# A change to a kernel

A Trainium2 kernel in Tile. Each change is traced through the code before it is run; then its result is given, and at the end why.

## The inputs

From the reference program:

~~~python
kernel_name = 'mk_hybrid_d2_jaxref_r8_9a4760'
~~~

The reference program's inputs, by name, type and shape:

~~~text
L0_attn_a_x: float32 [2, 512, 512]
L0_attn_a_Wq_d: float32 [512, 12]
L0_attn_a_bq_d: float32 [12]
L0_attn_a_W_qk: float32 [12, 128]
L0_attn_a_b_qk: float32 [128]
L0_attn_a_Wkv_d: float32 [512, 4]
L0_attn_a_bkv_d: float32 [4]
L0_attn_a_Wv_u: float32 [4, 512]
L0_attn_a_bv_u: float32 [512]
L0_attn_a_Wo: float32 [512, 512]
L0_attn_a_bo: float32 [512]
L0_attn_b_Wq: float32 [4096, 512]
L0_attn_b_Wkr: float32 [512, 512]
L0_attn_b_Wdk: float32 [512, 512]
L0_attn_b_Wupk: float32 [512, 512]
L0_attn_b_Wupv: float32 [1024, 512]
L0_attn_b_Wo: float32 [512, 4096]
L0_ffn_weight: float32 [512, 512]
L0_ffn_bias: float32 [512]
L0_ffn_lora_A: float32 [3, 16, 512]
L0_ffn_lora_B: float32 [3, 512, 16]
L0_ffn_lora_start_indices: int32 [4]
L1_attn_a_wq_a: float32 [192, 512]
L1_attn_a_q_norm_w: float32 [192]
L1_attn_a_wq_b: float32 [6144, 192]
L1_attn_a_wkv_a: float32 [128, 512]
L1_attn_a_kv_norm_w: float32 [64]
L1_attn_a_wkv_b: float32 [8192, 64]
L1_attn_a_wo: float32 [512, 4096]
L1_attn_b_qkv_w: float32 [512, 1536]
L1_attn_b_qkv_b: float32 [1536]
L1_attn_b_out_w: float32 [512, 512]
L1_attn_b_out_b: float32 [512]
L1_ffn_W_base: float32 [512, 512]
L1_ffn_b_base: float32 [512]
L1_ffn_W_router: float32 [8, 512]
L1_ffn_A: float32 [8, 16, 512]
L1_ffn_B: float32 [8, 512, 16]
~~~

## The kernel

This version passes the check below. Parts that the changes do not touch are left out, as marked.

~~~python
from contextlib import ExitStack
import numpy as np
import concourse.bass as bass
import concourse.tile as tile
from concourse import mybir
from concourse._compat import with_exitstack
from concourse.masks import make_identity
F32 = mybir.dt.float32
I32 = mybir.dt.int32
AF = mybir.ActivationFunctionType
ALU = mybir.AluOpType
AX = mybir.AxisListType
B, S, D = 2, 512, 512
P = 128
NT = S // P
KC = D // P
NTILES = B * NT
H = 32
class Block:
    def __init__(self, ctx, tc, x, out):
        nc = self.nc = tc.nc
        self.tc = tc
        self.out = out
        pool = lambda name, bufs, **kw: ctx.enter_context(tc.tile_pool(name=name, bufs=bufs, **kw))
# ... lines 25 to 27 left out
        self.small = pool("small", 6)
        self.psum = pool("psum", 2, space=bass.MemoryType.PSUM)
        self.turns = 0
        self.x = []
        for t in range(NTILES):
            xt = self.const.tile([P, D], F32, tag=f"x{t}", name=f"x{t}")
            nc.sync.dma_start(out=xt, in_=x[t])
            self.x.append(xt)
        self.room = self.const.tile([P, 4 * KC * S], F32, tag="room", name="room")
        parts = self.room.rearrange("p (n c s) -> p n c s", n=4, c=KC)
        self.xT = [parts[:, b] for b in range(B)]
        self.spare = [parts[:, 2 + i] for i in range(2)]
        self.spare_turn = 0
        self.ident = self.const.tile([P, P], F32, tag="ident", name="ident")
        make_identity(nc, self.ident)
        self.mhalf = self.const.tile([P, 1], F32, tag="mhalf", name="mhalf")
        nc.gpsimd.memset(self.mhalf, -0.5)
        self.mask = self.const.tile([P, S], F32, tag="mask", name="mask")
        nc.gpsimd.memset(self.mask, 0.0)
        nc.gpsimd.affine_select(
            out=self.mask, in_=self.mask, compare_op=ALU.is_ge, fill=-1e30, base=S - P,
            pattern=[[-1, S]], channel_multiplier=1,
        )
        self.mask_back = self.const.tile([P, S], F32, tag="mask_back", name="mask_back")
        nc.gpsimd.memset(self.mask_back, 0.0)
        back = self.mask_back[:, S - P :]
        nc.gpsimd.affine_select(
            out=back, in_=back, compare_op=ALU.is_ge, fill=-1e30, base=0,
            pattern=[[1, P]], channel_multiplier=-1,
        )
    def load(self, src, shape, tag, bufs=None, dtype=F32, pool=None):
        t = (pool or self.w).tile(shape, dtype, tag=tag, name=tag, bufs=bufs)
        self.nc.sync.dma_start(out=t, in_=src)
        return t
    def load_row(self, src, width, tag, parts=P, dtype=F32, pool=None):
        t = (pool or self.w).tile([parts, width], dtype, tag=tag, name=tag, bufs=1)
        self.nc.sync.dma_start(out=t, in_=src.broadcast_to([parts, width]))
        return t
    def other(self):
        self.spare_turn ^= 1
        return self.spare[self.spare_turn]
    def bank(self, tag, bufs):
        return self.psum.tile([P, 512], F32, tag=tag, name=tag, bufs=bufs)
    def proj(self):
        return self.bank("pj", 2)
    def tr(self):
        return self.bank("tp", 2)
    def sc(self):
        return self.bank("sc", 3)
    def av(self):
        return self.bank("av", 1)
    def turn(self):
        self.turns = (self.turns + 1) % 8
        tag, bufs = (
            ("sc", 3), ("pj", 2), ("tp", 2), ("sc", 3), ("pj", 2), ("tp", 2), ("sc", 3), ("av", 1)
        )[self.turns]
        return self.bank(tag, bufs)
    def sm(self, width, tag, bufs=None):
        return self.small.tile([P, width], F32, tag=tag, name=tag, bufs=bufs)
    def chain(self, out, pairs):
        for i, (lhsT, rhs) in enumerate(pairs):
            last = self.nc.tensor.matmul(
                out, lhsT, rhs, start=(i == 0), stop=(i == len(pairs) - 1)
            )
        return last.ins
    def layernorm(self, t, bank=None, back=False):
        nc = self.nc
        stats = self.sm(6, "ln_stats")
        nc.vector.bn_stats(stats, self.x[t])
        mv = self.sm(2, "ln_mv")
        nc.vector.bn_aggr(mv, stats)
        rstd = self.inv_sqrt(mv[:, 1:2], 1.0, 1e-5)
        xn = self.work.tile([P, D], F32, tag="xn", name="xn")
        nc.vector.tensor_scalar(xn, self.x[t], mv[:, 0:1], rstd, ALU.subtract, ALU.mult)
        tp = (bank or self.tr)()
        for c in range(KC):
            nc.tensor.transpose(tp[:, bass.ts(c, P)], xn[:, bass.ts(c, P)], self.ident)
        rows = tp.rearrange("p (c q) -> p c q", c=KC)
        if back and t % 2:
            rows = rows[:, :, ::-1]
        nc.scalar.copy(self.xT[t // NT][:, :, bass.ts(t % NT, P)], rows)
    def inv_sqrt(self, v, scale, eps):
        ve = self.sm(1, "ve")
        self.nc.vector.tensor_scalar(ve, v, scale, eps, ALU.mult, ALU.add)
        r = self.sm(1, "rstd")
        self.nc.gpsimd.tensor_tensor(r, ve, self.mhalf, ALU.pow)
        return r
    def layernorm_all(self, back=False):
        for t in range(NTILES):
            self.layernorm(t, back=back)
    def add_bias(self, bias):
        for t in range(NTILES):
            self.nc.gpsimd.tensor_tensor(self.x[t], self.x[t], bias, ALU.add)
    def add_to_x(self, t, ps):
        self.nc.vector.tensor_tensor(self.x[t], ps, self.x[t], ALU.add)
    TRIANGLE = NT * (NT + 1) // 2 * P
    @staticmethod
    def of_tile(qt):
        lo = qt * (qt + 1) // 2 * P
        return slice(lo, lo + (qt + 1) * P)
    def softmax(self, qk, probs):
        nc = self.nc
        for qt in range(NT):
            kv = (qt + 1) * P
            ps = self.turn()
            lhsT, rhs = qk(qt, kv)
            nc.tensor.matmul(ps[:, :kv], lhsT, rhs, start=True, stop=True)
            nmax = self.sm(1, "nmax")
            nc.vector.tensor_tensor_reduce(
                out=ps[:, :kv],
                in0=ps[:, :kv],
                in1=(self.mask_back if qt % 2 else self.mask)[:, S - kv :],
                op0=ALU.add,
                op1=ALU.min,
                scale=-1.0,
                scalar=3e38,
                accum_out=nmax,
            )
            total = self.sm(1, "total")
            row = probs[:, self.of_tile(qt)]
            nc.scalar.activation(row, ps[:, :kv], AF.Exp, bias=nmax, scale=-1.0, accum_out=total)
            inv = self.sm(1, "inv")
            nc.vector.reciprocal(inv, total)
            nc.gpsimd.tensor_scalar(row, row, inv, 1.0, ALU.mult, ALU.mult)
    STEP = 3 * P
    WIDE = 3 * STEP + S
    def turned(self, probs, out, h):
        for qt in range(NT):
            kv = (qt + 1) * P
            at = h * self.WIDE + qt * self.STEP
            self.nc.vector.transpose(out[:, at : at + kv], probs[:, self.of_tile(qt)])
    def attend(self, banks, parts):
        first = lambda i, j: j // 4 + (i > j % 4 if j // 4 % 2 else i < j % 4)
        stop = [max(j for j in range(S // 32) if first(i, j) < NT) for i in range(4)]
        for j in range(S // 32):
            for rows, values, probs in parts:
                for i, bank in enumerate(banks):
                    q0 = first(i, j)
                    if q0 == NT:
                        continue
                    row = probs[32 * i : 32 * i + 32, q0 * self.STEP + 32 * j :]
                    rhs = bass.AP(
                        tensor=row.tensor,
                        offset=row.offset,
                        ap=[list(row.ap[0]), [self.WIDE, 4], [self.STEP, NT - q0], [1, 32]],
                    )
                    out = bank[rows].rearrange("p (h t q) -> p h t q", h=4, t=NT)
                    self.nc.tensor.matmul(
                        out[:, :, q0:],
                        values(i, j),
                        rhs,
                        start=(j == 0),
                        stop=(j == stop[i]),
                    )
    def gather(self, banks, out, copies):
        to = out.rearrange("p h (t i q) -> p i h t q", i=4, q=32)
        for i, bank in enumerate(banks):
            of = bank.rearrange("p (h t q) -> p h t q", h=4, t=NT)
            copies[i](to[:, i, :, 0::2], of[:, :, 0::2])
            copies[i](to[:, 3 - i, :, 1::2], of[:, :, 1::2, ::-1])
    def spread(self, v, out):
        blocks = out.rearrange("p (t r) d -> p t r d", r=4)
        for r in range(4):
            for i in range(4):
                self.nc.sync.dma_start(
                    out=blocks[32 * i : 32 * i + 32, :, r], in_=v[32 * r : 32 * r + 32]
                )
    @staticmethod
    def run_quartets(n, score, maxima, transposed, values, after, extra=()):
        due, extra = [], list(extra)
        for u in range(-1, n + 1):
            pieces = [due.pop(0)] if due else []
            for j in range(NT):
                for m, (kind, g) in enumerate(
# ... lines 202 to 224 left out
def attn_latent_small(k, a):
    nc, tc = k.nc, k.tc
    with ExitStack() as ctx:
        lp = ctx.enter_context(tc.tile_pool(name="a", bufs=2))
        one = lambda shape, tag: lp.tile(shape, F32, tag=tag, name=tag, bufs=1)
# ... lines 230 to 246 left out
        keys = [one([P, S], f"keys{b}") for b in range(B)]
# ... lines 248 to 253 left out
        def prepare(b):
            xT = k.xT[b]
            cq = one([P, S], "cq")
            def latents():
                ps = k.turn()
                k.chain(ps, [(wkvd[:, c], xT[:, c]) for c in range(KC)])
                nc.vector.tensor_scalar(keys[b], ps, bkvc, None, ALU.add)
            def queries():
                ps = k.turn()
                k.chain(ps, [(wqd[:, c], xT[:, c]) for c in range(KC)])
                nc.vector.tensor_scalar(cq, ps, bqd, None, ALU.add)
            def heads(half):
                for g in range(4):
                    t = 4 * half + g
# ... lines 268 to 278 left out
            def values():
                tp = k.turn()
                for t in range(NT):
                    nc.tensor.transpose(tp[:, bass.ts(t, P)], keys[b][:, bass.ts(t, P)], k.ident)
                part = tp.rearrange("p (t d) -> p t d", t=NT)[:, :, 0:5]
                for i in range(4):
                    nc.vector.tensor_copy(vals[b][:, :, i, 5 * i : 5 * i + 5], part)
            norms = [lambda t=t: k.layernorm(b * NT + t, k.turn) for t in range(NT)]
            return norms + [latents, queries, lambda: heads(0), lambda: heads(1), values]
        def fold():
            wv_diag = one([P, KC, H, 4], "wv_diag")
            nc.vector.tensor_tensor(
# ... lines 291 to 300 left out
        def fold_bias():
            bv_rep = one([P, KC, P], "wv_diag")
            nc.vector.tensor_copy(bv_rep, bvu.unsqueeze(2).broadcast_to([P, KC, P]))
            ps = k.turn()
            k.chain(ps, [(bv_rep[:, c], wo[:, c]) for c in range(KC)])
            bias = one([P, D], "bias_all")
            nc.vector.tensor_tensor(bias, ps, bo, ALU.add)
            k.add_bias(bias)
# ... lines 309 to 313 left out
        qm, probs, sums, ctxs = {}, {}, {}, {}
        rows = [slice(32 * g, 32 * g + 32) for g in range(4)]
        def score(u, qt, g):
            b, half, i = quartets[u]
            ps = k.turn()
# ... lines 319 to 329 left out
        def maxima(u):
            b, half, i = quartets[u]
            tp = k.turn()
            for qt in range(NT):
                nc.tensor.transpose(tp[:, bass.ts(qt, P)], nm[u % 2][:, qt], k.ident)
            t = lp.tile([P, S], F32, tag="qm", name="qm")
            nc.vector.tensor_tensor(t, tp, qs[b][:, 4 * half + i], ALU.add)
            qm[u] = t
        def transposed(u, kc, g):
            b, half, i = quartets[u]
            if (u, kc) not in probs:
# ... lines 341 to 343 left out
                else:
                    pool, tag, bufs = ((lp, "pT", 2), (k.w, "w8", 5))[n - 1]
                    probs[u, kc] = pool.tile([P, 4, S], F32, tag=tag, name="pt", bufs=bufs)
# ... lines 347 to 351 left out
        def values(u):
            b, half, i = quartets[u]
            acc = k.turn()
            for kc in range(NT):
                pt = probs.pop((u, kc))
                for g in range(4):
                    nc.tensor.matmul(
                        acc[rows[g]],
                        vals[b][:, kc, i],
                        pt[:, g],
                        start=(kc == 0),
                        stop=(kc == NT - 1),
                    )
            if i == 0:
                sums[b, half] = one([P, S], "raw")
                nc.scalar.copy(sums[b, half], acc)
            else:
                nc.vector.tensor_tensor(sums[b, half], acc, sums[b, half], ALU.add)
# ... lines 370 to 390 left out
        def flatten(u):
            b, half, i = quartets[u]
            if (half, i) != (1, 3):
                return
            view = ctxs[b].rearrange("p e (t g) i d -> p t e (g i d)", g=4)
            flat = one([P, NT, P], "flat")
            nc.gpsimd.tensor_copy(flat.rearrange("p t (e f) -> p t e f", e=2), view)
            ctxs[b] = flat
# ... lines 399 to 416 left out
def ffn_lora(k, a):
    nc, tc = k.nc, k.tc
    R = 48
    with ExitStack() as ctx:
        lp = ctx.enter_context(tc.tile_pool(name="f0", bufs=2))
# ... lines 422 to 424 left out
        bias = k.load_row(a["f0_bias"], D, "bias")
        starts = k.load_row(a["f0_starts"], 4, "f0_starts", dtype=I32)
        rows = k.load(a["c_lora"], [P, 4], "c_lora", 1)
        startf = lp.tile([P, 4], F32, tag="startf", name="startf")
        nc.vector.tensor_copy(startf, starts)
        c = lp.tile([P, 4], F32, tag="le", name="le")
        nc.vector.tensor_scalar(c, startf, rows[:, 3:4], None, ALU.is_le)
        r = lp.tile([P, 3], F32, tag="rank", name="rank")
        both = lp.tile([P, 2], F32, tag="both", name="both")
# ... lines 434 to 437 left out
        coef = lp.tile([P, 1], F32, tag="coef", name="coef")
        nc.vector.tensor_reduce(coef, r, AX.X, ALU.add)
        nc.vector.tensor_scalar(la, la, coef, None, ALU.mult)
        adapted = [k.w.tile([P, KC, D], F32, tag="w8", name="adapted", bufs=5) for b in range(B)]
# ... lines 442 to 459 left out
def attn_gqa(k, a):
    nc, tc = k.nc, k.tc
    G, J = 8, 4
    with ExitStack() as ctx:
        lp = ctx.enter_context(tc.tile_pool(name="b", bufs=2))
        one = lambda shape, tag: lp.tile(shape, F32, tag=tag, name=tag, bufs=1)
# ... lines 466 to 470 left out
        def load(g):
            return dict(
                wq=k.load(a["b_wq"][g], [P, KC, J * P], "w8", 5),
                wo=k.load(a["b_wo"][g], [P, J, D], "w8", 5),
                wk=k.load(a["b_wk"][g], [P, KC, P], "w3", 6),
                wupv=k.load(a["b_wupv"][g], [P, KC, P], "w3", 6),
            )
        w = {0: load(0)}
        k.layernorm_all(back=True)
        ckvT = []
        for b in range(B):
            ck = one([P, KC, S], f"ckvT{b}")
            for m in range(KC):
                ps = k.proj()
                k.chain(ps, [(wdk[:, c, bass.ts(m, P)], k.xT[b][:, c]) for c in range(KC)])
                nc.scalar.copy(ck[:, m], ps)
            ckvT.append(ck)
        def rope(ps, kind, out):
            cos, sin = tables["cos" + kind], tables["sin" + kind]
            t2 = k.work.tile([P, S], F32, tag="xn", name="t2")
            nc.vector.tensor_tensor(out, ps, cos, ALU.mult)
            nc.vector.tensor_tensor(t2[0:64], ps[64:128], sin[64:128], ALU.mult)
            nc.vector.tensor_tensor(t2[64:128], ps[0:64], sin[0:64], ALU.mult)
            nc.gpsimd.tensor_tensor(out, out, t2, ALU.add)
        keys, vals = {}, {}
        def prepare_keys(g, b):
            ps = k.turn()
            for c in range(KC):
                for n in range(4):
                    strip = slice(32 * n, 32 * n + 32)
                    src = ckvT[b] if n % 2 else k.xT[b]
                    nc.tensor.matmul(
# ... lines 503 to 508 left out
            kt = lp.tile([P, S], F32, tag="kT", name="kT", bufs=3)
            rope(ps, "k", kt)
            keys[g, b] = kt
        def prepare_values(g, b):
            ps = k.turn()
            for t in range(NT):
                k.chain(
                    ps[:, bass.ts(t, P)],
                    [(ckvT[b][:, c, bass.ts(t, P)], w[g]["wupv"][:, c]) for c in range(KC)],
                )
            vt = lp.tile([P, NT, P], F32, tag="v", name="v")
            nc.scalar.copy(vt.rearrange("p t d -> p (t d)"), ps)
            vals[g, b] = lp.tile([P, S // 32, P], F32, tag="vals", name="vals")
            k.spread(vt, vals[g, b])
        qs, ctxs = {}, {}
        turned = one([P, J * k.WIDE], "turned")
        def queries(u):
            g, b, j = u
            ps = k.turn()
            k.chain(ps, [(w[g]["wq"][:, c, bass.ts(j, P)], k.xT[b][:, c]) for c in range(KC)])
            q = qs[u] = lp.tile([P, S], F32, tag="q", name="q")
            rope(ps, "q", q)
        def softmax(u):
            g, b, j = u
            q = qs.pop(u)
            probs = k.other().rearrange("p t s -> p (t s)")
            k.softmax(lambda qt, kv: (q[:, bass.ts(qt, P)], keys[g, b][:, :kv]), probs)
            return probs
        def values(g, b):
            banks = [k.turn() for i in range(4)]
            v = vals[g, b]
            k.attend(banks, [(slice(0, P), lambda i, n: v[32 * i : 32 * i + 32, n], turned)])
            c = ctxs[g, b] = lp.tile([P, J, S], F32, tag="ctxT", name="ctxT", bufs=1)
            k.gather(banks, c, [nc.scalar.copy] * 4)
        def output(g, b, t):
            ps = k.turn()
            c = ctxs[g, b]
            k.chain(ps, [(c[:, i, bass.ts(t, P)], w[g]["wo"][:, i]) for i in range(J)])
            k.add_to_x(b * NT + t, ps)
        groups = [(g, b) for g in range(G) for b in range(B)]
        units = [(g, b, j) for g, b in groups for j in range(J)]
        def beside(m, j):
            before = groups[m - 1] if 0 < m <= len(groups) else None
            if before and j == 1:
                values(*before)
            if m < len(groups) and j == 2 and m + 1 < len(groups):
                prepare_keys(*groups[m + 1])
            if before and j == 2:
                output(*before, 0)
                output(*before, 1)
            if j == 3 and m + 1 < len(groups):
                prepare_values(*groups[m + 1])
            if before and j == 3:
                output(*before, 2)
            if m > 1 and j == 0:
                output(*groups[m - 2], 3)
            if m < len(groups) and groups[m][1] == 1 and j == 1 and groups[m][0] + 1 < G:
                w[groups[m][0] + 1] = load(groups[m][0] + 1)
        with tc.manual_schedule(engines={mybir.EngineType.PE}):
            prepare_keys(0, 0)
            queries(units[0])
            prepare_values(0, 0)
            probs = {}
            for n in range(len(units) + J + 1):
                if n + 1 < len(units):
                    queries(units[n + 1])
                if n < len(units):
                    probs[n] = softmax(units[n])
                beside(*divmod(n, J))
                if n - 1 in probs:
                    k.turned(probs.pop(n - 1), turned, (n - 1) % J)
def attn_mla(k, a):
    nc, tc = k.nc, k.tc
    G, J, E = 8, 4, 8
    QL, KL = 192, 64
    scale = float(1.0 / np.sqrt(np.float32(192)))
    with ExitStack() as ctx:
        lp = ctx.enter_context(tc.tile_pool(name="m", bufs=2))
        one = lambda shape, tag: lp.tile(shape, F32, tag=tag, name=tag, bufs=1)
        wa = k.load(a["m_wa"], [P, KC, QL + KL + 64], "w8", 5)
        cosq, sinq = one([P, S], "cosq"), one([P, S], "sinq")
        nc.sync.dma_start(out=cosq, in_=a["c_m_cosq"])
        nc.sync.dma_start(out=sinq, in_=a["c_m_sinq"])
        def load(g):
            w = dict(
                qn=k.load(a["m_wqn"][g], [P, J, QL], "w3", 6),
                wk=k.load(a["m_wk"][g], [P, J, KL], "w3", 6),
                wv=k.load(a["m_wv"][g], [P, J, KL], "w3", 6),
                wo=k.load(a["m_wo"][g], [P, J, D], "w8", 5),
                lat=lp.tile([P, J, KL], F32, tag="q_lat", name="q_lat", bufs=3),
                pe=lp.tile([P, J, 64], F32, tag="q_pe", name="q_pe", bufs=3),
                rest=lp.tile([P, J, 64], F32, tag="q_rest", name="q_rest", bufs=3),
            )
            nc.sync.dma_start(out=w["pe"], in_=a["m_wpe0"][g])
            nc.sync.dma_start(out=w["rest"][64:128], in_=a["m_wpe1"][g])
            return w
        lat0 = [one([P, S], f"lat0_{b}") for b in range(B)]
        lat1 = [one([P, S], f"lat1_{b}") for b in range(B)]
        kT = [one([P, S], f"kT{b}") for b in range(B)]
        vals = [one([P, S // 32, KL], f"vals{b}") for b in range(B)]
        with tc.tile_pool(name="m0", bufs=2) as first:
            nw = first.tile([P, QL + KL], F32, tag="nw", name="nw", bufs=1)
            nc.sync.dma_start(out=nw, in_=a["m_nw"].broadcast_to([P, QL + KL]))
            cosk = first.tile([P, NT, 32], F32, tag="cosk", name="cosk", bufs=1)
            sink = first.tile([P, NT, 32], F32, tag="sink", name="sink", bufs=1)
            nc.sync.dma_start(out=cosk, in_=a["c_m_cosk"])
            nc.sync.dma_start(out=sink, in_=a["c_m_sink"])
            w = [load(0), load(1)]
            k.layernorm_all(back=True)
            for t in range(NTILES):
                b, tt = divmod(t, NT)
                cols = bass.ts(tt, P)
                ps = k.proj()
                k.chain(ps[:, :320], [(k.xT[b][:, c, cols], wa[:, c]) for c in range(KC)])
                if tt == 0:
                    latents = first.tile([P, NT, KL], F32, tag="latents", name="latents")
                y = first.tile([P, 320], F32, tag="y", name="y")
                for lo, hi in ((0, QL), (QL, QL + KL)):
                    junk = first.tile([P, QL], F32, tag="junk", name="junk")
                    ss = k.sm(1, "ss")
                    nc.scalar.activation(
                        junk[:, : hi - lo], ps[:, lo:hi], AF.Square, accum_out=ss
                    )
                    r = k.inv_sqrt(ss, 1.0 / (hi - lo), 1e-6)
                    nc.vector.scalar_tensor_tensor(
                        y[:, lo:hi], ps[:, lo:hi], r, nw[:, lo:hi], ALU.mult, ALU.mult
                    )
                nc.vector.tensor_copy(latents[:, tt], y[:, QL : QL + KL])
                x1, x2 = ps[:, 256:288], ps[:, 288:320]
                co, si = cosk[:, tt], sink[:, tt]
                t1 = first.tile([P, 4, 32], F32, tag="kr", name="kr")
# ... lines 640 to 643 left out
                rot = y[:, 256:320].rearrange("p (g e d) -> p e g d", g=2, e=2)
                part = lambda i: t1[:, i].rearrange("p (g d) -> p g d", g=2)
                nc.vector.tensor_tensor(rot[:, 0], part(0), part(1), ALU.subtract)
                nc.vector.tensor_tensor(rot[:, 1], part(2), part(3), ALU.add)
                y2 = first.tile([P, 2, KL], F32, tag="y2", name="y2")
                nc.gpsimd.tensor_copy(y2, y[:, 128:192].unsqueeze(1).broadcast_to([P, 2, KL]))
                tp = k.tr()
                nc.tensor.transpose(tp[:, 0:P], y[:, 0:128], k.ident)
                nc.tensor.transpose(
                    tp[:, P : 2 * P], y2.rearrange("p e c -> p (e c)"), k.ident
                )
                nc.tensor.transpose(tp[:, 2 * P : 3 * P], y[:, 192:320], k.ident)
                nc.scalar.copy(lat0[b][:, cols], tp[:, 0:P])
                nc.scalar.copy(lat1[b][:, cols], tp[:, P : 2 * P])
                nc.scalar.copy(kT[b][:, cols], tp[:, 2 * P : 3 * P])
                if tt == NT - 1:
                    k.spread(latents, vals[b])
        pp = ctx.enter_context(tc.tile_pool(name="mp", bufs=1))
        turned = [
            k.room[:, : J * k.WIDE],
            pp.tile([P, J * k.WIDE], F32, tag="turned", name="turned"),
        ]
        def fold_keys(w):
            ps = k.turn()
            for j in range(J):
                nc.tensor.matmul(
                    ps[:, bass.ts(j, KL)], w["qn"][:, j, 0:P], w["wk"][:, j], start=True, stop=True
                )
            nc.vector.tensor_copy(w["lat"].rearrange("p j c -> p (j c)"), ps[:, : J * KL])
            ps = k.turn()
            for j in range(J):
                nc.tensor.matmul(
                    ps[:64, bass.ts(j, KL)], w["qn"][:, j, P:QL], w["wk"][:, j], start=True, stop=True
                )
            nc.vector.tensor_copy(w["rest"][:64].rearrange("p j c -> p (j c)"), ps[:64, : J * KL])
        def fold_values(grp, heads):
            if grp not in ms:
                ms[grp] = lp.tile([P, J, D], F32, tag="fold", name="fold", bufs=1)
            m = ms[grp]
            for j in heads:
                ps = k.turn()
                for e, w in enumerate(ws[grp]):
                    nc.tensor.matmul(
                        ps[64 * e : 64 * e + 64], w["wv"][:, j], w["wo"][:, j], start=True, stop=True
                    )
                nc.scalar.copy(m[:, j], ps)
        qs, ms, ctxs = {}, {}, {}
        swap = [(i + 16) % 32 for i in range(32)]
        def queries(u):
            grp, b, h = u
            v = ws[grp][h // J]
            j = slice(h % J, h % J + 2)
            cols = lambda t: t.rearrange("p j c -> p (j c)")
            lat, pe = k.turn(), k.turn()
            nc.tensor.matmul(lat, cols(v["lat"][:, j]), lat0[b], start=True, stop=False)
            nc.tensor.matmul(pe, cols(v["pe"][:, j]), lat0[b], start=True, stop=False)
            for ps, half in ((lat, slice(0, 64)), (pe, slice(64, 128))):
# ... lines 701 to 703 left out
            t1 = k.work.tile([P, S], F32, tag="xn", name="t1")
            t2 = k.work.tile([P, S], F32, tag="xn", name="t2")
# ... lines 706 to 708 left out
            for e in range(2):
                half = slice(64 * e, 64 * e + 64)
                q = lp.tile([P, S], F32, tag="q", name="q", bufs=4)
                nc.scalar.mul(q[0:64], lat[half], scale)
                nc.gpsimd.tensor_tensor(q[64:128], t1[half], t2[half], ALU.add)
                qs[grp, b, h + e] = q
        probs = [k.room[:, J * k.WIDE :], pp.tile([P, k.TRIANGLE], F32, tag="probs", name="probs")]
        def softmax(u):
            grp, b, h = u
            q = qs.pop(u)
            k.softmax(lambda qt, kv: (q[:, bass.ts(qt, P)], kT[b][:, :kv]), probs[h % 2])
            return probs[h % 2]
        def values(grp, b):
            banks = [k.turn() for i in range(4)]
            k.attend(
                banks,
                [
                    (
                        slice(64 * e, 64 * e + 64),
                        lambda i, j: vals[b][32 * i : 32 * i + 32, j],
                        turned[e],
                    )
                    for e in range(2)
                ],
            )
            c = ctxs[grp, b] = lp.tile([P, J, S], F32, tag="ctxT", name="ctxT", bufs=1)
            k.gather(banks, c, [nc.scalar.copy] * 3 + [nc.vector.tensor_copy])
        def output(grp, b, t):
            ps = k.turn()
            c = ctxs[grp, b]
            k.chain(ps, [(c[:, i, bass.ts(t, P)], ms[grp][:, i]) for i in range(J)])
            k.add_to_x(b * NT + t, ps)
        ws = {0: w}
        groups = [(grp, b) for grp in range(G // 2) for b in range(B)]
        units = [(grp, b, h) for grp, b in groups for h in range(E)]
        def beside(m, h):
            before = groups[m - 1] if 0 < m <= len(groups) else None
            grp, b = groups[m] if m < len(groups) else (None, None)
            more = b == 1 and grp + 1 < G // 2
            if before and h == 1:
                values(*before)
            if before and h in (3, 4, 6, 7):
                output(*before, (3, 4, 6, 7).index(h))
            if b == 1 and h in (0, 2):
                fold_values(grp, (h, h + 1))
            if more and h in (2, 3):
                ws.setdefault(grp + 1, []).append(load(2 * grp + h))
            if more and h in (5, 7):
                fold_keys(ws[grp + 1][h // 7])
        with tc.manual_schedule(engines={mybir.EngineType.PE}):
            for v in w:
                fold_keys(v)
            queries(units[0])
            states = {}
            for n in range(len(units) + E):
                if n % 2 == 0 and n + 2 < len(units):
                    queries(units[n + 2])
                if n < len(units):
                    states[n] = softmax(units[n])
                beside(*divmod(n, E))
                if n - 1 in states:
                    h = (n - 1) % E
                    k.turned(states.pop(n - 1), turned[h // J], h % J)
def ffn_moe(k, a, last=False):
    nc, tc = k.nc, k.tc
    E, R = 8, 16
    with ExitStack() as ctx:
        lp = ctx.enter_context(tc.tile_pool(name="f1", bufs=3))
        w = k.load(a["f1_w"], [P, KC, D], "w8", 5)
        war = k.load(a["f1_ar"], [P, KC, E * R + E], "w3", 6)
        wb = k.load(a["f1_b"], [P, D], "w3", 6)
        bias = k.load_row(a["f1_bias"], D, "bias")
        order = k.load_row(a["c_order"], E, "c_order")
        k.layernorm_all()
        k.add_bias(bias)
        def best(p, name):
            top = k.sm(1, name)
            nc.vector.tensor_reduce(top, p, AX.X, ALU.max)
            cand = lp.tile([P, E], F32, tag="cand", name="cand")
            nc.vector.scalar_tensor_tensor(cand, p, top, order, ALU.is_equal, ALU.mult)
            first = k.sm(1, "first")
            nc.vector.tensor_reduce(first, cand, AX.X, ALU.max)
            hot = lp.tile([P, E], F32, tag="hot" + name, name="hot" + name)
            nc.vector.tensor_scalar(hot, cand, first, None, ALU.is_equal)
            return top, hot
        def front(t):
# ... lines 795 to 800 left out
            p = lp.tile([P, E], F32, tag="p", name="p")
            nc.scalar.activation(p, logits, AF.Exp, bias=nmax, scale=1.0)
            p1, hot1 = best(p, "p1")
            rest = lp.tile([P, E], F32, tag="rest", name="rest")
# ... lines 805 to 810 left out
            c1 = lp.tile([P, E], F32, tag="c1", name="c1")
            nc.vector.tensor_scalar(c1, hot1, p1, None, ALU.mult)
            c2 = lp.tile([P, E], F32, tag="c2", name="c2")
            nc.vector.scalar_tensor_tensor(c2, hot2, p2, c1, ALU.mult, ALU.add)
            comb = lp.tile([P, E], F32, tag="comb", name="comb")
            nc.vector.tensor_scalar(comb, c2, inv, 2.0, ALU.mult, ALU.mult)
            hw = lp.tile([P, E, R], F32, tag="hw", name="hw")
# ... lines 818 to 824 left out
        def back(t, hw):
            b, cols = t // NT, bass.ts(t % NT, P)
            tp = k.tr()
            nc.tensor.transpose(tp[:, :P], hw.rearrange("p e r -> p (e r)"), k.ident)
            hT = lp.tile([P, P], F32, tag="hT", name="hT")
            nc.scalar.copy(hT, tp[:, :P])
            ps = k.sc()
            k.chain(ps, [(k.xT[b][:, c, cols], w[:, c]) for c in range(KC)] + [(hT, wb)])
            k.add_to_x(t, ps)
            if last:
                nc.sync.dma_start(out=k.out[t], in_=k.x[t])
# ... lines 836 to 842 left out
def causal_exact(k, a):
    nc, tc = k.nc, k.tc
    limit = 16.0 * (33000.0 / 513.0) ** 2
    with ExitStack() as ctx:
        lp = ctx.enter_context(tc.tile_pool(name="g", bufs=1))
        tile_of = lambda shape, tag, dtype=F32: lp.tile(shape, dtype, tag=tag, name=tag)
# ... lines 849 to 872 left out
        flag = k.const.tile([1, 1], I32, tag="g_flag", name="g_flag")
        nc.vector.tensor_copy(flag, every)
        return nc.values_load(flag[0:1, 0:1], min_val=0, max_val=1)
def attn_mha(k, a, exact):
    nc, tc = k.nc, k.tc
    T = 4
    scale = 0.25
    spare = 16
    masked = -66504.0 / scale
    with ExitStack() as ctx:
        lp = ctx.enter_context(tc.tile_pool(name="h", bufs=2))
        one = lambda shape, tag: lp.tile(shape, F32, tag=tag, name=tag, bufs=1)
# ... lines 885 to 908 left out
        rows = [slice(32 * g, 32 * g + 32) for g in range(4)]
# ... lines 910 to 912 left out
        def rotated(b, w, bias, out, queues):
            full = k.other()
            for tt in range(T):
# ... lines 916 to 919 left out
                t2 = lp.tile([P, S], F32, tag="qm", name="t2")
# ... lines 921 to 931 left out
        def prepare(b):
            rotated(b, wq, bq, q, (nc.sync, nc.sync))
            last = rotated(b, wk, bk, kk, (nc.sync, nc.scalar))
            with tc.issue_after(last):
                values(b)
        def values(b):
            for t in range(NT):
                ps = k.sc()
                k.chain(ps, [(k.xT[b][:, c, bass.ts(t, P)], wv[:, c]) for c in range(KC)])
                nc.vector.tensor_tensor(
                    v[:, t * H * 17 : (t + 1) * H * 17].rearrange("p (h d) -> p h d", d=17)[:, :, 0:16],
                    ps.rearrange("p (h d) -> p h d", d=16),
                    bv.rearrange("p (h d) -> p h d", d=16),
                    ALU.add,
                )
        def core(b, causal):
            qm, probs, raws = {}, {}, {}
            ctxt = lp.tile([P, NT, D], F32, tag="ctx", name="ctx", bufs=1)
            if not causal:
                wide = S + (NT - 1) * P
                add = lp.tile([P, wide], F32, tag="add", name="add", bufs=1)
                addT = lp.tile([P, wide], F32, tag="addT", name="addT", bufs=1)
                for m, sign in ((add, 1), (addT, -1)):
# ... lines 955 to 959 left out
                    )
            def score(u, qt, g):
                kv = (qt + 1) * P if causal else S
                ps = k.turn()
# ... lines 964 to 983 left out
            def maxima(u):
                tp = k.turn()
                for qt in range(NT):
                    nc.tensor.transpose(tp[:, bass.ts(qt, P)], nm[u % 2][:, qt], k.ident)
                t = lp.tile([P, S], F32, tag="qm", name="qm")
                nc.vector.tensor_tensor(t, tp, q[:, u], ALU.add)
                qm[u] = t
            def transposed(u, kc, g):
                if (u, kc) not in probs:
                    pt = lp.tile([P, 4, S], F32, tag="pT", name="pt") if kc % 2 else k.other()
# ... lines 994 to 1015 left out
            def values(u):
                acc = k.turn()
                for kc in range(NT):
                    pt = probs.pop((u, kc))[0]
                    lo = kc * P if causal else 0
                    for g in range(4):
                        nc.tensor.matmul(
                            acc[rows[g], lo:],
                            v_of(kc, 4 * u + g),
                            pt[:, g, lo:],
                            start=(kc == 0),
                            stop=(kc == NT - 1),
                        )
                raws[u] = lp.tile([P, S], F32, tag="raw", name="raw")
                nc.scalar.copy(raws[u], acc)
# ... lines 1031 to 1066 left out
def kernel_body(ctx: ExitStack, tc: tile.TileContext, a: dict, out: bass.AP):
    k = Block(ctx, tc, a["x"], out)
    attn_latent_small(k, a)
    ffn_lora(k, a)
    attn_gqa(k, a)
    ffn_lora(k, a)
    attn_mla(k, a)
    exact = causal_exact(k, a)
    ffn_moe(k, a)
    attn_mha(k, a, exact)
    ffn_moe(k, a, last=True)
def _kmajor(w):
    return w.reshape(-1, P, w.shape[-1]).transpose(1, 0, 2)
def _back(a, axis):
    t = np.arange(S).reshape(NT, P)
    t[1::2] = t[1::2, ::-1]
    return a.take(t.reshape(S), axis)
def _constants():
    p = np.arange(P)
    f = np.float32
    c = {}
    c["c_own"] = (
        np.arange(H)[None, None, :] == (np.arange(KC)[None, :, None] * 8 + p[:, None, None] // 16)
    ).astype(f)
    c["c_lora"] = np.concatenate(
        [p[:, None] % 64 // 16 == np.arange(3), p[:, None] // 64], 1
    ).astype(f)
    c["c_order"] = (8.0 - np.arange(8, dtype=f))[None, :]
    c["c_spare"] = -(p[:, None] % 32 == 16).astype(f)
    pos = np.arange(S, dtype=f)
    inv = (1.0 / 10000.0 ** (np.arange(0, 128, 2, dtype=f) / f(128))).astype(f)
    ang = np.outer(pos, inv).astype(f)
    cos = np.concatenate([np.cos(ang), np.cos(ang)], -1).T
    sin = np.concatenate([np.sin(ang), -np.sin(ang)], -1).T
    scale = f(1.0) / np.sqrt(f(128))
    rot = (np.arange(64) < 32)[:, None]
    rot = np.concatenate([rot, rot])
    cos, sin = _back(cos, 1), _back(sin, 1)
    c["c_b_cosq"], c["c_b_sinq"] = cos * scale, sin * scale
    c["c_b_cosk"], c["c_b_sink"] = np.where(rot, cos, f(1)), np.where(rot, sin, f(0))
    inv = (1.0 / 10000.0 ** (np.arange(0, 64, 2, dtype=f) / f(64))).astype(f)
    ang = np.outer(pos, inv).astype(f)
    cos, sin = _back(np.cos(ang), 0), _back(np.sin(ang), 0)
    scale = f(1.0) / np.sqrt(f(192))
    at = p % 64 // 32 * 16 + p % 16
    sign = np.where(p % 32 < 16, f(-1), f(1))[:, None]
    c["c_m_cosq"] = cos.T[at] * scale
    c["c_m_sinq"] = sin.T[at] * sign * scale
    c["c_m_cosk"] = cos.reshape(NT, P, 32).transpose(1, 0, 2)
    c["c_m_sink"] = sin.reshape(NT, P, 32).transpose(1, 0, 2)
    inv = (1.0 / 10000.0 ** (np.arange(0, 8, dtype=f) / f(8))).astype(f)
    ang = np.outer(pos, inv).astype(f)
    cos, sin = np.tile(np.cos(ang), (1, 16)).T, np.tile(np.sin(ang), (1, 16)).T
    first = (p % 16 < 8)[:, None]
    c["c_h_cos"], c["c_h_sin"] = cos, np.where(first, -sin, sin)
    return {n: np.ascontiguousarray(v, dtype=f) for n, v in c.items()}
def _layout(i):
    o = {}
    o["x"] = i["L0_attn_a_x"].reshape(NTILES, P, D)
    wide = lambda w, n: np.pad(w, ((0, 0), (0, 32 - n)))
    wide = lambda w, n: np.pad(w, ((0, 0), (0, 32 - n)))
    wide = lambda w, n: np.pad(w, ((0, 0), (0, 32 - n)))
    o["a_wqd"] = _kmajor(np.tile(wide(i["L0_attn_a_Wq_d"], 12), 4))
    o["a_bqd"] = np.tile(np.pad(i["L0_attn_a_bq_d"], (0, 20)), 4).reshape(P, 1)
    o["a_wkvd"] = _kmajor(np.tile(wide(i["L0_attn_a_Wkv_d"], 4), 4))
    spare = np.zeros(28, np.float32)
    spare[0] = 1.0
    o["a_bkvc"] = np.tile(np.concatenate([i["L0_attn_a_bkv_d"], spare]), 4).reshape(P, 1)
    wqk = i["L0_attn_a_W_qk"].reshape(12, 2, 4, 4, 4).transpose(0, 1, 3, 2, 4)
    wqk = np.pad(wqk, ((0, 20), (0, 0), (0, 0), (0, 0), (0, 28))).reshape(32, 2, 4, P)
    o["a_wqk"] = wqk.transpose(2, 0, 1, 3).reshape(P, 2, P)
    bqk = i["L0_attn_a_b_qk"].reshape(2, 4, 4, 4).transpose(0, 2, 1, 3)
    o["a_bqk"] = np.pad(bqk, ((0, 0), (0, 0), (0, 0), (0, 28))).reshape(8, P).T
    o["a_wvT"] = _kmajor(i["L0_attn_a_Wv_u"].T)
    o["a_bvu"] = i["L0_attn_a_bv_u"].reshape(KC, P).T
# ... lines 1142 to 1145 left out
    twice = lambda w: np.tile(np.pad(w, ((0, 16), (0, 0))), (2, 1))
# ... lines 1147 to 1149 left out
    heads = lambda w, n: w.reshape(n, w.shape[0] // n, w.shape[1])
# ... lines 1151 to 1191 left out
def kernel(**inputs):
# ... lines 1193 to 1198 left out
    aps = {
        n: nc.dram_tensor(f"in_{n}", v.shape, mybir.dt.from_np(v.dtype), kind="ExternalInput").ap()
        for n, v in arrays.items()
    }
    out = nc.dram_tensor("out_0", (NTILES, P, D), F32, kind="ExternalOutput").ap()
# ... lines 1204 to 1208 left out
~~~

## The check

Each version is built for the chip and then run in the instruction-level simulator with its race detector on. The run must end, and the outputs must be finite and agree with the reference within bounds. A version can fail by a data race, a semaphore race, a deadlock, NaN or inf, wrong values, a read of memory that it has not written, or a refusal by the build. The simulator fills memory that was never written with NaN and refuses most reads of bytes that still belong to an earlier tile. Tile gives a tile its slot at its first write; tiles of one tag take their slots in the order in which the code first writes them, while other ready work may be reordered; a deadlock over slots is found when the kernel is built. The race detector takes semaphore waits and drains, with what follows from them, as order. Queue order serves between TensorE's matmuls and transposes, except in the row-tile case below; on another engine it does not order a compute instruction's write after an earlier compute instruction's read, whatever the distance. It also counts as data races, when nothing orders them, two engines on one PSUM bank and 32-partition quadrant, reads included; two matmuls from different row tiles of one tiling mode into one bank and quadrant; and two Pool instructions in which different Q7 cores both read or both write the same 16 partitions, the cores being counted from each operand's start partition. A wait on an engine's compute instruction covers its earlier compute instructions. Most reads of SBUF or PSUM bytes last written under another tensor's name are refused, padding included.

## Change 1, to the kernel above

~~~diff
--- before.py
+++ after.py
@@ -50,7 +50,7 @@
         )
         self.mask_back = self.const.tile([P, S], F32, tag="mask_back", name="mask_back")
         nc.gpsimd.memset(self.mask_back, 0.0)
-        back = self.mask_back[:, S - P :]
+        back = self.mask_back[:, :P]
         nc.gpsimd.affine_select(
             out=back, in_=back, compare_op=ALU.is_ge, fill=-1e30, base=0,
             pattern=[[1, P]], channel_multiplier=-1,
@@ -105,7 +105,8 @@
         rows = tp.rearrange("p (c q) -> p c q", c=KC)
         if back and t % 2:
             rows = rows[:, :, ::-1]
-        nc.scalar.copy(self.xT[t // NT][:, :, bass.ts(t % NT, P)], rows)
+        at = self.PLACE[t % NT] if back else t % NT
+        nc.scalar.copy(self.xT[t // NT][:, :, bass.ts(at, P)], rows)
     def inv_sqrt(self, v, scale, eps):
         ve = self.sm(1, "ve")
         self.nc.vector.tensor_scalar(ve, v, scale, eps, ALU.mult, ALU.add)
@@ -120,23 +121,33 @@
             self.nc.gpsimd.tensor_tensor(self.x[t], self.x[t], bias, ALU.add)
     def add_to_x(self, t, ps):
         self.nc.vector.tensor_tensor(self.x[t], ps, self.x[t], ALU.add)
+    ORDER = (3, 1, 0, 2)
+    PLACE = (2, 1, 3, 0)
+    KEYS = ((256, 384), (128, 384), (128, 512), (0, 512))
     TRIANGLE = NT * (NT + 1) // 2 * P
-    @staticmethod
-    def of_tile(qt):
-        lo = qt * (qt + 1) // 2 * P
-        return slice(lo, lo + (qt + 1) * P)
-    def softmax(self, qk, probs):
+    ROW = (1152, 896, 512, 0)
+    def softmax(self, q, keys, probs):
         nc = self.nc
         for qt in range(NT):
-            kv = (qt + 1) * P
+            lo, hi = self.KEYS[qt]
+            kv = hi - lo
             ps = self.turn()
-            lhsT, rhs = qk(qt, kv)
-            nc.tensor.matmul(ps[:, :kv], lhsT, rhs, start=True, stop=True)
+            for i in range(4):
+                at = self.PLACE[qt] * P + 32 * i
+                a, b = (lo + 32 * i, hi) if qt % 2 else (lo, hi - P + 32 * i + 32)
+                nc.tensor.matmul(
+                    ps[32 * i : 32 * i + 32, a - lo : b - lo],
+                    q[:, at : at + 32],
+                    keys[:, a:b],
+                    start=True,
+                    stop=True,
+                )
             nmax = self.sm(1, "nmax")
+            row = probs[:, self.ROW[qt] : self.ROW[qt] + kv]
             nc.vector.tensor_tensor_reduce(
-                out=ps[:, :kv],
+                out=row,
                 in0=ps[:, :kv],
-                in1=(self.mask_back if qt % 2 else self.mask)[:, S - kv :],
+                in1=self.mask_back[:, :kv] if qt % 2 else self.mask[:, S - kv :],
                 op0=ALU.add,
                 op1=ALU.min,
                 scale=-1.0,
@@ -144,47 +155,49 @@
                 accum_out=nmax,
             )
             total = self.sm(1, "total")
-            row = probs[:, self.of_tile(qt)]
-            nc.scalar.activation(row, ps[:, :kv], AF.Exp, bias=nmax, scale=-1.0, accum_out=total)
+            nc.scalar.activation(row, row, AF.Exp, bias=nmax, scale=-1.0, accum_out=total)
             inv = self.sm(1, "inv")
             nc.vector.reciprocal(inv, total)
             nc.gpsimd.tensor_scalar(row, row, inv, 1.0, ALU.mult, ALU.mult)
     STEP = 3 * P
-    WIDE = 3 * STEP + S
+    WIDE = 4 * STEP
     def turned(self, probs, out, h):
-        for qt in range(NT):
-            kv = (qt + 1) * P
-            at = h * self.WIDE + qt * self.STEP
-            self.nc.vector.transpose(out[:, at : at + kv], probs[:, self.of_tile(qt)])
+        out = out[:, h * self.WIDE : (h + 1) * self.WIDE]
+        last = self.ROW[0]
+        self.nc.vector.transpose(out[:, self.WIDE - P :], probs[:, last : last + P])
+        self.nc.vector.transpose(out[:, :last], probs[:, :last])
     def attend(self, banks, parts):
-        first = lambda i, j: j // 4 + (i > j % 4 if j // 4 % 2 else i < j % 4)
-        stop = [max(j for j in range(S // 32) if first(i, j) < NT) for i in range(4)]
-        for j in range(S // 32):
+        def tiles(i, j):
+            kt = self.ORDER[j // 4]
+            return NT - kt - (i > j % 4 if kt % 2 else i < j % 4)
+        blocks = [4 * self.PLACE[kt] + n for kt in range(NT) for n in range(4)]
+        stop = [[j for j in blocks if tiles(i, j)][-1] for i in range(4)]
+        for j in blocks:
             for rows, values, probs in parts:
                 for i, bank in enumerate(banks):
-                    q0 = first(i, j)
-                    if q0 == NT:
+                    n = tiles(i, j)
+                    if not n:
                         continue
-                    row = probs[32 * i : 32 * i + 32, q0 * self.STEP + 32 * j :]
+                    row = probs[32 * i : 32 * i + 32, 32 * j :]
                     rhs = bass.AP(
                         tensor=row.tensor,
                         offset=row.offset,
-                        ap=[list(row.ap[0]), [self.WIDE, 4], [self.STEP, NT - q0], [1, 32]],
+                        ap=[list(row.ap[0]), [self.WIDE, 4], [self.STEP, n], [1, 32]],
                     )
                     out = bank[rows].rearrange("p (h t q) -> p h t q", h=4, t=NT)
                     self.nc.tensor.matmul(
-                        out[:, :, q0:],
+                        out[:, :, :n],
                         values(i, j),
                         rhs,
-                        start=(j == 0),
+                        start=(j == blocks[0]),
                         stop=(j == stop[i]),
                     )
     def gather(self, banks, out, copies):
         to = out.rearrange("p h (t i q) -> p i h t q", i=4, q=32)
         for i, bank in enumerate(banks):
             of = bank.rearrange("p (h t q) -> p h t q", h=4, t=NT)
-            copies[i](to[:, i, :, 0::2], of[:, :, 0::2])
-            copies[i](to[:, 3 - i, :, 1::2], of[:, :, 1::2, ::-1])
+            copies[i](to[:, i, :, 0::2], of[:, :, 3::-2])
+            copies[i](to[:, 3 - i, :, 1::2], of[:, :, 2::-2, ::-1])
     def spread(self, v, out):
         blocks = out.rearrange("p (t r) d -> p t r d", r=4)
         for r in range(4):
@@ -532,7 +545,7 @@
             g, b, j = u
             q = qs.pop(u)
             probs = k.other().rearrange("p t s -> p (t s)")
-            k.softmax(lambda qt, kv: (q[:, bass.ts(qt, P)], keys[g, b][:, :kv]), probs)
+            k.softmax(q, keys[g, b], probs)
             return probs
         def values(g, b):
             banks = [k.turn() for i in range(4)]
@@ -669,18 +682,16 @@
                 nc.tensor.matmul(
                     ps[:, bass.ts(j, KL)], w["qn"][:, j, 0:P], w["wk"][:, j], start=True, stop=True
                 )
-            nc.vector.tensor_copy(w["lat"].rearrange("p j c -> p (j c)"), ps[:, : J * KL])
+            nc.scalar.copy(w["lat"].rearrange("p j c -> p (j c)"), ps[:, : J * KL])
             ps = k.turn()
             for j in range(J):
                 nc.tensor.matmul(
                     ps[:64, bass.ts(j, KL)], w["qn"][:, j, P:QL], w["wk"][:, j], start=True, stop=True
                 )
-            nc.vector.tensor_copy(w["rest"][:64].rearrange("p j c -> p (j c)"), ps[:64, : J * KL])
-        def fold_values(grp, heads):
-            if grp not in ms:
-                ms[grp] = lp.tile([P, J, D], F32, tag="fold", name="fold", bufs=1)
-            m = ms[grp]
-            for j in heads:
+            nc.scalar.copy(w["rest"][:64].rearrange("p j c -> p (j c)"), ps[:64, : J * KL])
+        def fold_values(grp):
+            m = ms[grp] = lp.tile([P, J, D], F32, tag="fold", name="fold", bufs=1)
+            for j in range(J):
                 ps = k.turn()
                 for e, w in enumerate(ws[grp]):
                     nc.tensor.matmul(
@@ -716,7 +727,7 @@
         def softmax(u):
             grp, b, h = u
             q = qs.pop(u)
-            k.softmax(lambda qt, kv: (q[:, bass.ts(qt, P)], kT[b][:, :kv]), probs[h % 2])
+            k.softmax(q, kT[b], probs[h % 2])
             return probs[h % 2]
         def values(grp, b):
             banks = [k.turn() for i in range(4)]
@@ -749,12 +760,12 @@
                 values(*before)
             if before and h in (3, 4, 6, 7):
                 output(*before, (3, 4, 6, 7).index(h))
-            if b == 1 and h in (0, 2):
-                fold_values(grp, (h, h + 1))
-            if more and h in (2, 3):
-                ws.setdefault(grp + 1, []).append(load(2 * grp + h))
-            if more and h in (5, 7):
-                fold_keys(ws[grp + 1][h // 7])
+            if b == 1 and h == 0:
+                fold_values(grp)
+            if more and h in (1, 2):
+                ws.setdefault(grp + 1, []).append(load(2 * grp + 1 + h))
+            if more and h in (4, 5):
+                fold_keys(ws[grp + 1][h - 4])
         with tc.manual_schedule(engines={mybir.EngineType.PE}):
             for v in w:
                 fold_keys(v)
@@ -1080,7 +1091,7 @@
 def _back(a, axis):
     t = np.arange(S).reshape(NT, P)
     t[1::2] = t[1::2, ::-1]
-    return a.take(t.reshape(S), axis)
+    return a.take(t[list(Block.ORDER)].reshape(S), axis)
 def _constants():
     p = np.arange(P)
     f = np.float32
@@ -1123,8 +1134,6 @@
 def _layout(i):
     o = {}
     o["x"] = i["L0_attn_a_x"].reshape(NTILES, P, D)
-    wide = lambda w, n: np.pad(w, ((0, 0), (0, 32 - n)))
-    wide = lambda w, n: np.pad(w, ((0, 0), (0, 32 - n)))
     wide = lambda w, n: np.pad(w, ((0, 0), (0, 32 - n)))
     o["a_wqd"] = _kmajor(np.tile(wide(i["L0_attn_a_Wq_d"], 12), 4))
     o["a_bqd"] = np.tile(np.pad(i["L0_attn_a_bq_d"], (0, 20)), 4).reshape(P, 1)
~~~

### Trace

1. The diff in order.
 - `back` moves to `mask_back[:, :P]`.
 - `layernorm` places tile `t % NT` at `PLACE[...]` when `back`.
 - New `ORDER`, `PLACE`, `KEYS`, `ROW` replace `of_tile`.
 - `softmax` takes `q, keys`. It issues four 32-row matmuls per query tile into a `turn()` bank, and the reduce now writes `row` in SBUF. Exp runs in place.
 - `WIDE` goes from 1664 to 1536, and `turned` makes two transposes.
 - `attend` and `gather` are re-indexed to reversed query-tile order.
 - Callers pass `keys[g, b]` and `kT[b]`.
 - `fold_keys` evacuates on ScalarE. `fold_values` does all heads at h=0, loads move to h=1,2 and folds to h=4,5.
 - `_back` permutes by `ORDER`. Duplicate `wide` lines go.

2. Placement. `ORDER=(3,1,0,2)` gives tile 3 at position 0, 1 at 1, 0 at 2 and 2 at 3. `PLACE=(2,1,3,0)` is its inverse. Causal keys for qt=0 are {0}, at 256:384. For qt=1 they are {0,1}, at 128:384. For qt=2 they are {0,1,2}, at 128:512. For qt=3 they fill 0:512. `KEYS` agrees with all four. The tables through `_back` follow position, and the MLA loop reads `xT`, `cosk` and `latents` all by position `tt`, so these are consistent.

3. Masks. For even qt the diagonal block is the last one (256:384 and 384:512), and `mask[:, S - kv:]` masks the last P columns. For odd qt it is the first one (128:256 and 0:128), and `mask_back[:, :kv]` now has its triangle in the first P columns, keeping column - row >= 0. Both fit. The rest of `mask_back` is 0.0 by memset over the full width.

4. Do probabilities and `turned` line up? `ROW` puts qt=3 at 0:512, qt=2 at 512:896, qt=1 at 896:1152 and qt=0 at 1152:1280. `turned` copies 0:1152 as is, and 1152:1280 to 1408:1536. `attend` addresses n*384 + 32j. With n=0, j=0 that is 0. With n=1, j=4 it is 512. With n=2, j=4 it is 896. With n=3, j=8 it is 1152+256=1408. Every block matches. The unfilled gap 1152:1408 would need n=3 with j below 8 or n=2 with j>=12, but `tiles` for kt=1 or 3 is at most 3, and kt=2 (j>=12) gives at most 2. The gap is never read.

5. Accumulation in `attend`. `blocks` starts at 4*PLACE[0]=8. There kt=0 and j%4=0, so `tiles` is 4 for every i, and the starting matmul covers all 512 columns of the bank. A middle trip, j=4: kt=1, i=0 gives 3-(0>0)=3, and i=1 gives 2. Last, j=3: kt=3, i=3 gives 1-(3>3)=1, and i=0 gives 1. `stop[i]` is the last j in the list with a nonzero count. `values(i, j)` stays indexed by position. This closes. Row tiles i write separate banks, as before.

6. `gather`. Bank tile index t' is 3-qt. `3::-2` gives t'=3,1, which are qt=0,2. `2::-2` gives t'=2,0, which are qt=1,3, with the queries reversed. The destinations `0::2` and `1::2` match.

7. Sizes. In MLA `room` holds 8192 columns. `J*WIDE`=6144 leaves 2048 for `probs[0]`, which needs 1280. `TRIANGLE`=1280 fits `probs[1]`. Each `spare` has 2048. All fit, and `turned` shrinks.

8. The new score matmuls, legality. The stationary operand is `q[:, at:at+32]` with K=128 and M=32. Output starts are partitions 0, 32, 64, 96, which are legal column tiles. All use the one full row tile, so no row-tile conflict in the bank arises. Per the Trainium skill's PSUM page, `start=True` clears the written bits of the bank in the written quadrant, and each strip has its own quadrant. No strip disturbs another.

9. Which bytes of `ps` do they write? Take qt=0, lo=256, hi=384, kv=128.
 - i=0: a=256, b=384-128+32=288, so `ps[0:32, 0:32]`.
 - i=1: `ps[32:64, 0:64]`.
 - i=2: `ps[64:96, 0:96]`.
 - i=3: `ps[96:128, 0:128]`.
 
 For qt=1, lo=128, hi=384, kv=256: i=0 writes 0:256, i=1 writes 32:256 and i=3 writes 96:256. For qt=3, i=3 writes `ps[96:128, 96:512]`. The staircase above (even) or below (odd) the diagonal is left out.

10. Who reads the left-out bytes? The `tensor_tensor_reduce` reads `in0=ps[:, :kv]`, all 128 partitions by kv columns. For qt=0 that includes `ps[0:32, 32:128]`, which no instruction wrote under this tile. Could something else have filled them? `ps = self.turn()` makes a fresh tile each time, and nothing memsets it. The same skill page states that `first_mm` clears only bits, and bytes the matmul does not write keep their old data. So the bytes hold whatever an earlier tile in that bank left.

11. Does the mask excuse this? Arithmetically, adding -1e30 to a finite stale score leaves about -1e30 and Exp gives 0, so silicon with finite leftovers would give right numbers. The mask is applied after the operand is read, however, and the check refuses most reads of bytes that still belong to an earlier tile. If a bank were never written, NaN + -1e30 would be NaN. The read occurs on every schedule, since the slices are static. The old code wrote `ps[:, :kv]` with one full matmul, so it had no such gap.

12. MLA schedule. At b=1, h=0 `fold_values` consumes both `wv` and `wo`. Loads at h=1,2 use 2*grp+2 and 2*grp+3, and folds at h=4,5 use indices 0 and 1. A fourth `q_lat` or `q_pe` slot reuses the first weight set's, last read by `queries` for h=2, issued at h=0 of b=1. `fold` with bufs=1 is rewritten at b=1, h=0, after the previous group's outputs during b=0. No cycle appears. ScalarE may read PSUM, so its copies are legal.

13. Lines left out of `_layout`, `__init__`, `prepare_keys` and `queries` are not needed for step 10. The removed `wide` duplicates are identical definitions.

14. Weighing. Index algebra, sizes and ordering close. The certain fault is the reduce over `ps[:, :kv]` after strip matmuls that skip the masked staircase, met at the first softmax tile of `attn_gqa`. The forecast is a refused read of bytes still belonging to an earlier PSUM tile.

Verdict before the run: it reads memory that it has not written, or goes out of bounds (chance of passing: 6 in 100).

### Result

The version read memory that it had not written, or went out of bounds.

~~~text
RuntimeError: Attempt to read data for psum tensor sc_2973 (id: 635) accessed memory that's potentially conflicting with
  - sc_2499 (line 70, id: 597)
~~~

## Trying a fix

Step 10 found it: `sc_2973` (id 635) is a score bank the reduce reads through `ps[:, :kv]`, and `sc_2499` (id 597), from `bank` at line 70, still owns the skipped bytes. Those diagonal-block bytes need a finite write; zeroing them keeps the short strips.

~~~diff
--- before.py
+++ after.py
@@ -133,4 +133,6 @@
             kv = hi - lo
             ps = self.turn()
+            diag = 0 if qt % 2 else kv - P
+            nc.vector.memset(ps[:, diag : diag + P], 0.0)
             for i in range(4):
                 at = self.PLACE[qt] * P + 32 * i
~~~

The memset covers every byte that the strips skip, and the strips cover all other columns of `ps[:, :kv]`. Each strip overlaps the memset, so Tile orders it afterwards, and `start=True` overwrites the zeros. Masked zeros become -1e30 and vanish in Exp. The new risk is that VectorE now makes the first write of each score bank, which shifts slot order beside the manual PE schedule. Code order per tag makes a cycle unlikely; a hidden value fault remains possible. Chance of passing: 83 in 100.

The patched version passed the check.

The pass confirms that zeroing the diagonal block before the strips gives the reduce defined data; the patched version was not run on a chip. It cures the fault: no stale value can reach the sum, whatever an earlier tile left. The strips stay, but each score tile now takes a VectorE write that the matmuls wait for, over bytes partly overwritten. `attn_gqa` and `attn_mla` share this `softmax`, so one place serves both.

## Why change 1 failed

The rule that decides the case comes from the check: most reads of bytes that still belong to an earlier tile are refused, this reduce's among them, even where the mask would make their value harmless. Before the change one full matmul wrote all of `ps[:, :kv]`. On a chip (not run), PSUM keeps old data, and leftovers far smaller than 1e30 in size plus -1e30 give Exp 0, so likely only the checker objects, unless a NaN or a value of that size was left there.

The trace in hindsight. The forecast was right, by the real cause. Steps 9 and 10 decided it: the strip columns against the reduce's slice, with `turn()` giving a fresh tile. Step 14's place, the "first softmax tile of `attn_gqa`", is likely but not pinned by the message. The patched version keeps the strips, the index changes and the moved folds and passes, so the refusal came from the bytes that the strips skip. Step 13 set the left-out lines aside, and the verdict did not rest on them.

To carry over. When a full-tile matmul is cut into strips that skip masked blocks, compare the written columns of each partition group with the reader's slice; a mask added in the reading instruction does not make unwritten bytes legal to read. If leftovers are kept on purpose, check that every byte that is read was last written under the same live tile.
